# Splitting the self-attention weight load into four parts and reordering the input DMAs

A Trainium2 kernel in raw Bass, reviewed for correctness before it was run.

## The reference

~~~python
import numpy as np
import jax
import jax.numpy as jnp
def _softmax(x, axis=-1):
    return jax.nn.softmax(x, axis=axis)
def _gelu(x):
    return jax.nn.gelu(x, approximate=True)
def _silu(x):
    return jax.nn.silu(x)
def _sigmoid(x):
    return jax.nn.sigmoid(x)
def _layernorm(x, axis=-1, eps=1e-05):
    m = jnp.mean(x, axis=axis, keepdims=True)
    v = jnp.var(x, axis=axis, keepdims=True)
    return (x - m) / jnp.sqrt(v + eps)
def _scatter_add(tgt, idx, src, axis=0):
    return tgt.at[idx].add(src)
def _segment_sum(src, seg, n):
    return jax.ops.segment_sum(src, seg, n)
kernel_name = 'mk_decoder_postln_d1_seqx_r8_1de5f0'
def setup_inputs(seed: int=0):
    np.random.seed(seed)
    _w = jnp.asarray
    def _rec_inputs():
        import jax
        import jax.numpy as jnp
        _rk = jax.random.key(seed)
        x = -0.0002928 + 1 * jax.random.normal(jax.random.fold_in(_rk, 1), (4, 512, 128), jnp.float32)
        _lenS = 512 - jax.random.randint(jax.random.fold_in(_rk, 7), (4,), 0, max(1, 512 // 4) + 1, jnp.int32)
        _lenS2 = 77 - jax.random.randint(jax.random.fold_in(_rk, 8), (4,), 0, max(1, 77 // 4) + 1, jnp.int32)
        _ctx_1024P = jax.random.normal(jax.random.fold_in(_rk, 11), (4, 16, 128), jnp.float32)
        _ctx_1024c = jax.random.dirichlet(jax.random.fold_in(_rk, 511), 0.3 * jnp.ones((16,), jnp.float32), (4, 77))
        _ctx_1024t = jnp.einsum('bsk,bkd->bsd', _ctx_1024c, _ctx_1024P)
        _ctx_1024t = _ctx_1024t * jax.lax.rsqrt(jnp.mean(jnp.square(_ctx_1024t)) + 1e-12) * 0.953939
        ctx_1024 = -1.39393e-06 + 0.999914 * (_ctx_1024t + 0.3 * jax.random.normal(jax.random.fold_in(_rk, 611), (4, 77, 128), jnp.float32))
        return (x, ctx_1024)
    x, ctx_1024 = _rec_inputs()
    def _L0_attn_setup():
        import jax, jax.numpy as jnp
        import numpy as np
        NUM_HEADS = 16
        EMB = 128
        DH = 64
        B, S = (4, 256)
        key = jax.random.key(seed)
        ks = jax.random.split(key, 9)
        sc = lambda fan_in: 1.0 / np.sqrt(fan_in)
        Wq = jax.random.uniform(ks[0], (NUM_HEADS, EMB, DH), minval=-sc(EMB), maxval=sc(EMB))
        Wk = jax.random.uniform(ks[1], (NUM_HEADS, EMB, DH), minval=-sc(EMB), maxval=sc(EMB))
        Wv = jax.random.uniform(ks[2], (NUM_HEADS, EMB, DH), minval=-sc(EMB), maxval=sc(EMB))
        bq = jax.random.uniform(ks[3], (NUM_HEADS, DH), minval=-sc(EMB), maxval=sc(EMB))
        bk = jax.random.uniform(ks[4], (NUM_HEADS, DH), minval=-sc(EMB), maxval=sc(EMB))
        bv = jax.random.uniform(ks[5], (NUM_HEADS, DH), minval=-sc(EMB), maxval=sc(EMB))
        Wo = jax.random.uniform(ks[6], (NUM_HEADS * DH, EMB), minval=-sc(NUM_HEADS * DH), maxval=sc(NUM_HEADS * DH))
        bo = jax.random.uniform(ks[7], (EMB,), minval=-sc(NUM_HEADS * DH), maxval=sc(NUM_HEADS * DH))
        x = jax.random.normal(ks[8], (B, S, EMB), dtype=jnp.float32)
        return {'x': x, 'Wq': Wq, 'Wk': Wk, 'Wv': Wv, 'bq': bq, 'bk': bk, 'bv': bv, 'Wo': Wo, 'bo': bo}
    _L0_attn_all = _L0_attn_setup()
    _L0_attn_in = {k: v for k, v in _L0_attn_all.items() if k in ('Wq', 'Wk', 'Wv', 'bq', 'bk', 'bv', 'Wo', 'bo')}
    del _L0_attn_all
    def _L0_xattn_setup():
        import jax, jax.numpy as jnp
        import numpy as np
        EMBED_DIM = 128
        NUM_HEADS = 16
        DIM_K = EMBED_DIM // NUM_HEADS
        B, S = (2, 256)
        key = jax.random.key(seed)
        ks = jax.random.split(key, 7)
        scale = 1.0 / np.sqrt(EMBED_DIM)
        return {'query': jax.random.normal(ks[0], (B, S, EMBED_DIM), dtype=jnp.float32), 'key': jax.random.normal(ks[1], (B, S, EMBED_DIM), dtype=jnp.float32), 'value': jax.random.normal(ks[2], (B, S, EMBED_DIM), dtype=jnp.float32), 'Wq': jax.random.normal(ks[3], (EMBED_DIM, EMBED_DIM), dtype=jnp.float32) * scale, 'Wk': jax.random.normal(ks[4], (EMBED_DIM, EMBED_DIM), dtype=jnp.float32) * scale, 'Wv': jax.random.normal(ks[5], (EMBED_DIM, EMBED_DIM), dtype=jnp.float32) * scale, 'Wo': jax.random.normal(ks[6], (EMBED_DIM, EMBED_DIM), dtype=jnp.float32) * scale}
    _L0_xattn_all = _L0_xattn_setup()
    _L0_xattn_in = {k: v for k, v in _L0_xattn_all.items() if k in ('Wq', 'Wk', 'Wv', 'Wo')}
    del _L0_xattn_all
    def _L0_ffn_setup():
        import jax, jax.numpy as jnp
        import numpy as np
        FEATURES = 128
        D_IN = 128
        def fp8_gemm_optimized(x, input_scale, kernel, kernel_scale):
            s_in = input_scale[0]
            s_k = kernel_scale[0]
            x_q = (x.astype(jnp.float32) / s_in).astype(jnp.float8_e4m3fn)
            k_q = (kernel.astype(jnp.float32) / s_k).astype(jnp.float8_e4m3fn)
            y = jnp.dot(x_q.astype(jnp.float32), k_q.astype(jnp.float32), preferred_element_type=jnp.float32)
            return y * (s_in * s_k)
        key = jax.random.key(seed)
        kx, kk, kb = jax.random.split(key, 3)
        x = jax.random.normal(kx, (4, 1024, D_IN), dtype=jnp.float32)
        limit = np.sqrt(6.0 / (D_IN + FEATURES)).astype(np.float32)
        kernel = jax.random.uniform(kk, (D_IN, FEATURES), dtype=jnp.float32, minval=-limit, maxval=limit).astype(jnp.bfloat16)
        input_scale = jnp.ones((1,), dtype=jnp.float32)
        kernel_scale = jnp.ones((1,), dtype=jnp.float32)
        bias = jnp.zeros((FEATURES,), dtype=jnp.bfloat16)
        return {'x': x, 'kernel': kernel, 'input_scale': input_scale, 'kernel_scale': kernel_scale, 'bias': bias}
    _L0_ffn_all = _L0_ffn_setup()
    _L0_ffn_in = {k: v for k, v in _L0_ffn_all.items() if k in ('kernel', 'input_scale', 'kernel_scale', 'bias')}
    del _L0_ffn_all
    return {'x': x, 'ctx_1024': ctx_1024, 'L0_attn_Wq': _L0_attn_in['Wq'], 'L0_attn_Wk': _L0_attn_in['Wk'], 'L0_attn_Wv': _L0_attn_in['Wv'], 'L0_attn_bq': _L0_attn_in['bq'], 'L0_attn_bk': _L0_attn_in['bk'], 'L0_attn_bv': _L0_attn_in['bv'], 'L0_attn_Wo': _L0_attn_in['Wo'], 'L0_attn_bo': _L0_attn_in['bo'], 'L0_xattn_Wq': _L0_xattn_in['Wq'], 'L0_xattn_Wk': _L0_xattn_in['Wk'], 'L0_xattn_Wv': _L0_xattn_in['Wv'], 'L0_xattn_Wo': _L0_xattn_in['Wo'], 'L0_ffn_kernel': _L0_ffn_in['kernel'], 'L0_ffn_input_scale': _L0_ffn_in['input_scale'], 'L0_ffn_kernel_scale': _L0_ffn_in['kernel_scale'], 'L0_ffn_bias': _L0_ffn_in['bias']}
def reference(x, ctx_1024, L0_attn_Wq, L0_attn_Wk, L0_attn_Wv, L0_attn_bq, L0_attn_bk, L0_attn_bv, L0_attn_Wo, L0_attn_bo, L0_xattn_Wq, L0_xattn_Wk, L0_xattn_Wv, L0_xattn_Wo, L0_ffn_kernel, L0_ffn_input_scale, L0_ffn_kernel_scale, L0_ffn_bias):
    import jax
    import jax.numpy as jnp
    def _L0_attn_ref(x, Wq, Wk, Wv, bq, bk, bv, Wo, bo):
        import jax, jax.numpy as jnp
        import numpy as np
        NUM_HEADS = 16
        EMB = 128
        DH = 64
        B, S = (4, 256)
        seq_len = x.shape[1]
        q = jnp.einsum('bse,hed->bhsd', x, Wq) + bq[None, :, None, :]
        k = jnp.einsum('bse,hed->bhsd', x, Wk) + bk[None, :, None, :]
        v = jnp.einsum('bse,hed->bhsd', x, Wv) + bv[None, :, None, :]
        scores = jnp.einsum('bhsd,bhtd->bhst', q, k) / jnp.sqrt(jnp.float32(DH))
        causal = jnp.tril(jnp.ones((seq_len, seq_len), dtype=bool))
        scores = jnp.where(causal[None, None, :, :], scores, -jnp.inf)
        attn = jax.nn.softmax(scores, axis=-1)
        out = jnp.einsum('bhst,bhtd->bhsd', attn, v)
        out = out.transpose(0, 2, 1, 3).reshape(x.shape[0], seq_len, NUM_HEADS * DH)
        return out @ Wo + bo
    def _L0_xattn_ref(query, key, value, Wq, Wk, Wv, Wo):
        import jax, jax.numpy as jnp
        import numpy as np
        EMBED_DIM = 128
        NUM_HEADS = 16
        DIM_K = EMBED_DIM // NUM_HEADS
        B, S = (2, 256)
        b, s, e = query.shape
        def proj(x, W):
            y = x @ W.T
            return y.reshape(b, -1, NUM_HEADS, DIM_K).transpose(0, 2, 1, 3)
        q = proj(query, Wq)
        k = proj(key, Wk)
        v = proj(value, Wv)
        scores = jnp.einsum('bhqd,bhkd->bhqk', q, k) / jnp.sqrt(jnp.float32(DIM_K))
        attn = jax.nn.softmax(scores, axis=-1)
        x = jnp.einsum('bhqk,bhkd->bhqd', attn, v)
        x = x.transpose(0, 2, 1, 3).reshape(b, -1, e)
        return x @ Wo.T
    def _L0_ffn_ref(x, kernel, input_scale, kernel_scale, bias):
        import jax, jax.numpy as jnp
        import numpy as np
        FEATURES = 128
        D_IN = 128
        def fp8_gemm_optimized(x, input_scale, kernel, kernel_scale):
            s_in = input_scale[0]
            s_k = kernel_scale[0]
            x_q = (x.astype(jnp.float32) / s_in).astype(jnp.float8_e4m3fn)
            k_q = (kernel.astype(jnp.float32) / s_k).astype(jnp.float8_e4m3fn)
            y = jnp.dot(x_q.astype(jnp.float32), k_q.astype(jnp.float32), preferred_element_type=jnp.float32)
            return y * (s_in * s_k)
        dtype = jnp.bfloat16
        x = x.astype(dtype)
        orig_shape = x.shape
        x2 = x.reshape(-1, x.shape[-1])
        y = fp8_gemm_optimized(x2, input_scale, kernel, kernel_scale)
        y = y.astype(dtype) + bias
        return y.reshape(orig_shape[:-1] + (FEATURES,))
    x = _layernorm(x + _L0_attn_ref(x, L0_attn_Wq, L0_attn_Wk, L0_attn_Wv, L0_attn_bq, L0_attn_bk, L0_attn_bv, L0_attn_Wo, L0_attn_bo), axis=-1)
    x = _layernorm(x + _L0_xattn_ref(x, ctx_1024, ctx_1024, L0_xattn_Wq, L0_xattn_Wk, L0_xattn_Wv, L0_xattn_Wo), axis=-1)
    x = _layernorm(x + _L0_ffn_ref(x, L0_ffn_kernel, L0_ffn_input_scale, L0_ffn_kernel_scale, L0_ffn_bias), axis=-1)
    return x
_drawn_inputs = setup_inputs
def setup_inputs(seed=0):
    import zlib
    import numpy as np
    out = dict(_drawn_inputs(seed))
    spreads = {'L0_ffn_bias': (0.0, 0.1)}
    factors = {'L0_attn_Wq': 2.947, 'L0_attn_Wk': 2.939, 'L0_attn_bq': 8.0, 'L0_attn_bk': 8.0}
    for name, (base, spread) in spreads.items():
        noise = np.random.default_rng([zlib.crc32(name.encode()), seed]).standard_normal(out[name].shape)
        drawn = base * np.exp(spread * noise) if base else spread * noise
        out[name] = jnp.asarray(drawn.astype(out[name].dtype))
    for name, factor in factors.items():
        out[name] = (out[name] * factor).astype(out[name].dtype)
    return out
~~~

## The kernel before

This version passed the check below.

Parts that the change does not touch are left out, as marked.

~~~python
import numpy as np
import concourse.bass as bass
from concourse import mybir
from contextlib import ExitStack
B, S, E = 4, 512, 128
H, D = 16, 64
T = 128
NT = S // T
PAIRS = H // 2
UNITS = PAIRS * B
HALF = [slice(0, D), slice(D, 2 * D)]
def self_attention(nc, banks, attn_t, xT, w_qkv, b_qk, causal, ident_f, later, later_in):
    f32, f32r, bf16 = mybir.dt.float32, mybir.dt.float32r, mybir.dt.bfloat16
    ALU, ACT, AX = mybir.AluOpType, mybir.ActivationFunctionType, mybir.AxisListType
    ctx = ExitStack()
    with ctx:
        sb = lambda name, shape, dt=f32: ctx.enter_context(nc.sbuf_tensor(name, shape, dt))
        sem = lambda name: ctx.enter_context(nc.semaphore(name))
        x_t = sb("x_t", [128, B * S])
        x_hi = sb("x_hi", [128, B * S], f32r)
        x_lo = sb("x_lo", [128, B * S], f32r)
        w_all = sb("w_all", [128, PAIRS, 3, 2 * D])
        w_hi = sb("w_hi", [128, PAIRS, 2, 2 * D], f32r)
        w_lo = sb("w_lo", [128, PAIRS, 2, 2 * D], f32r)
        bias_qk = sb("bias_qk", [128, 2, PAIRS])
        neg_mask = sb("neg_mask", [128, S])
        unused = sb("unused", [128, 2, S], bf16)
        ident_r = sb("ident_r", [128, 128])
        ones64 = sb("ones64", [128, D])
        ones_r = sb("ones_r", [128, 128], f32r)
        q_hi, q_lo, k_hi, k_lo = (sb(n, [128, 3, S], f32r) for n in ("q_hi", "q_lo", "k_hi", "k_lo"))
        v_nat = sb("v_nat", [128, 4, NT, 2 * D])
        neg_max = sb("neg_max", [128, 2, NT, 128])
        shift = sb("shift", [128, 2, S], f32r)
        probs = sb("probs", [128, 2, 2560])
        p_sum = sb("p_sum", [128, 2, 2, S - T])
        ln_sum = sb("ln_sum", [128, S])
        r_near = sb("r_near", [128, S])
        r_neg = sb("r_neg", [128, S])
        st = banks[:, 0:2, :]
        mx = banks[:, 2:4, :]
        aux = [banks[:, 4, :], banks[:, 5, :]]
        o_ps = banks[:, 6, :]
        su = banks[:, 7, :]
        x_in = [sem(f"x_in{b}") for b in range(B)]
        w_in, w_rest_in, const_in = sem("w_in"), sem("w_rest_in"), sem("const_in")
        x_hi_out, x_lo_out, w_hi_out, w_lo_out, filled = (
            sem("x_hi_out"), sem("x_lo_out"), sem("w_hi_out"), sem("w_lo_out"), sem("filled"))
        v_part, qk_part = sem("v_part"), sem("qk_part")
        q_done, k_done, v_done, rows_done = sem("q_done"), sem("k_done"), sem("v_done"), sem("rows_done")
        max_done, st_done, o_done, sum_done = sem("max_done"), sem("st_done"), sem("o_done"), sem("sum_done")
        qh_out, kh_out, v_out, rows_out, exp_out = (
            sem("qh_out"), sem("kh_out"), sem("v_out"), sem("rows_out"), sem("exp_out"))
        ln_out, near_out = sem("ln_out"), sem("near_out")
        ql_out, kl_out, max_out, err_out, neg_out, o_out = (
            sem("ql_out"), sem("kl_out"), sem("max_out"), sem("err_out"), sem("neg_out"), sem("o_out"))
        masked, added, summed = sem("masked"), sem("added"), sem("summed")
        CONSTS = 16 * 3
        AT, STEP = (0, 1024, 1792, 1792 + 256), (512, 384, 384, 384)
        GROUPS = (((0, 0),), ((1, 0),), ((2, 0), (3, 256)))
        FILLS = (((3, 0),), ((2, 0),), ((1, 0), (0, 256)))
        def has(v):
            return 0 <= v < UNITS
        def place(v):
            return v // PAIRS, v % PAIRS
        def p_of(v, j, h, lo, hi):
            at = AT[j] + h * STEP[j]
            return probs[:, v % 2, at + lo:at + hi]
        block = ctx.enter_context(nc.Block())
        @block.tensor
        def _(pe):
            mm = nc.tensor.matmul
            def maxima(v, k):
                if k == 0:
                    pe.wait_ge(qh_out, v + 1)
                    pe.wait_ge(kh_out, v + 1)
                    if v:
                        pe.wait_ge(rows_out, v)
                if v or k:
                    pe.wait_ge(max_out, 3 * v + k)
                for i, at in FILLS[k]:
                    n = (i + 1) * T
                    for h in (0, 1):
                        last = mm(mx[:, h, at:at + n], q_hi[HALF[h], v % 3, i * T:(i + 1) * T], k_hi[HALF[h], v % 3, 0:n],
                                  start=True, stop=True)
                last.then_inc(max_done, 1)
            def scores(v, g):
                par = v % 3
                if g == 0:
                    pe.wait_ge(ql_out, v + 1)
                    pe.wait_ge(kl_out, v + 1)
                if v or g:
                    pe.wait_ge(exp_out, 3 * v + g)
                for j, at in GROUPS[g]:
                    ks, n = slice(j * T, (j + 1) * T), S - j * T
                    for c, (k, q) in enumerate(((k_hi, q_hi), (k_hi, q_lo), (k_lo, q_hi))):
                        for h in (0, 1):
                            mm(st[:, h, at:at + n], k[HALF[h], par, ks], q[HALF[h], par, j * T:S],
                               start=(c == 0), stop=False)
                    if g == 0:
                        pe.wait_ge(rows_out, v + 1)
                    for h in (0, 1):
                        last = mm(st[:, h, at:at + n], ones_r[HALF[h], :], shift[HALF[h], v % 2, j * T:S],
                                  start=False, stop=True)
                last.then_inc(st_done, 1)
            def rows(v):
                pe.wait_ge(max_out, 3 * v + 3)
                for i in range(NT):
                    for h in (0, 1):
                        last = nc.tensor.transpose(mx[:, h, i * D:(i + 1) * D], neg_max[HALF[h], v % 2, i, :],
                                                   ident_r[HALF[h], HALF[h]])
                last.then_inc(rows_done, 1)
            def sums(v):
                pe.wait_ge(summed, v + 1)
                if has(v + 3):
                    pe.wait_ge(v_out, v + 4)
                elif v:
                    pe.wait_ge(o_out, v)
                for h in (0, 1):
                    mm(su[HALF[h], 0:T], ones64[:, :], p_of(v, 0, h, 0, T), start=True, stop=True)
                for h in (0, 1):
                    last = mm(su[HALF[h], T:S], ones64[:, :], p_sum[:, v % 2, h, :], start=True, stop=True)
                last.then_inc(sum_done, 1)
            def weigh(v):
                pe.wait_ge(masked, 3 * v + 3)
                for j in range(NT):
                    for h in (0, 1):
                        last = mm(o_ps[HALF[h], j * T:S], v_nat[:, v % 4, j, HALF[h]], p_of(v, j, h, 0, S - j * T),
                                  start=(j == 0), stop=(j == NT - 1))
                last.then_inc(o_done, 1)
            def values(v, part):
                b, p = place(v)
                if part == 0:
                    if v >= 4:
                        pe.wait_ge(o_out, v - 3)
                    if p == 0:
                        pe.wait_ge(x_in[b], 16)
                else:
                    pe.wait_ge(v_part, 2 * v + 2)
                for i in (0, 1):
                    for h in (0, 1):
                        at, tile = (h + part) % 2, 2 * ((h + part) % 2) + i
                        last = mm(banks[:, 6 + at, i * T:(i + 1) * T],
                                  x_t[HALF[h], b * S + tile * T:b * S + (tile + 1) * T], w_all[HALF[h], p, 2, :],
                                  start=(part == 0 and i == 0), stop=(part == 1), skip_group_check=True)
                        if part == 0 and i == 1:
                            last.then_inc(v_part, 1)
                        if part == 1 and i == 1:
                            last.then_inc(v_done, 1)
            def project(v, part):
                b, p = place(v)
                xs = slice(b * S, (b + 1) * S)
                if part == 0:
                    if b == 0:
                        pe.wait_ge(w_lo_out, p + 1)
                    if p == 0:
                        pe.wait_ge(x_lo_out, b + 1)
                    if v:
                        pe.wait_ge(ql_out, v)
                        pe.wait_ge(kl_out, v)
                else:
                    pe.wait_ge(qk_part, 2 * v + 2)
                for c, (w, x) in enumerate(((w_hi, x_hi), (w_hi, x_lo), (w_lo, x_hi))):
                    for h in (0, 1):
                        qk = (h + part) % 2
                        last = mm(aux[qk], w[HALF[h], p, qk, :], x[HALF[h], xs],
                                  start=(part == 0 and c == 0), stop=(part == 1 and c == 2))
                        if part == 0 and c == 2:
                            last.then_inc(qk_part, 1)
                        if part == 1 and c == 2:
                            last.then_inc((q_done, k_done)[qk], 1)
            def slot(u):
                if has(u):
                    scores(u, 0)
                if has(u + 1):
                    maxima(u + 1, 0)
                if has(u + 2):
                    project(u + 2, 0)
                    values(u + 2, 0)
                if has(u):
                    scores(u, 1)
                if u == -2:
                    project(u + 2, 1)
                if has(u + 1):
                    maxima(u + 1, 1)
                if has(u + 2):
                    values(u + 2, 1)
                if has(u + 2) and u > -2:
                    project(u + 2, 1)
                if has(u):
                    scores(u, 2)
                if has(u + 1):
                    maxima(u + 1, 2)
                if has(u - 1):
                    sums(u - 1)
                    weigh(u - 1)
                if has(u + 1):
                    rows(u + 1)
            pe.wait_ge(w_in, 16)
            pe.wait_ge(const_in, CONSTS)
            pe.wait_ge(filled, 1)
            for u in range(-2, UNITS + 1):
                if u == -1:
                    pe.wait_ge(w_rest_in, 16)
                slot(u)
        @block.scalar
        def _(act):
            act.preload_act_table_set("natural_log_exp_and_others")
            def split_x(b):
                act.wait_ge(x_in[b], 16)
                nc.scalar.copy(x_hi[:, b * S:(b + 1) * S], x_t[:, b * S:(b + 1) * S]).then_inc(x_hi_out, 1)
            def exponentials(v, g):
                act.wait_ge(st_done, 3 * v + g + 1)
                j, n = GROUPS[g][0][0], STEP[g]
                nc.scalar.activation(probs[:, v % 2, AT[j]:AT[j] + 2 * n].rearrange("p (h s) -> p h s", h=2),
                                     st[:, :, 0:n], ACT.Exp, scale=D ** -0.5).then_inc(exp_out, 1)
            def slot(u):
                if has(u):
                    act.wait_ge(rows_done, u + 1)
                    nc.scalar.copy(shift[:, u % 2, :].rearrange("p (i h q) -> p h i q", i=NT, h=2),
                                   mx[:, :, 0:2 * T].rearrange("p h (i q) -> p h i q", i=NT)).then_inc(rows_out, 1)
                    exponentials(u, 0)
                    exponentials(u, 1)
                if has(u + 2):
                    v = u + 2
                    p = place(v)[1]
                    act.wait_ge(v_done, 2 * v + 2)
                    nc.scalar.copy(v_nat[:, v % 4, :, :].rearrange("p (k i) d -> p k (i d)", k=2),
                                   banks[:, 6:8, 0:2 * T]).then_inc(v_out, 1)
                    for w, (done, dst, out) in enumerate(((q_done, q_hi, qh_out), (k_done, k_hi, kh_out))):
                        act.wait_ge(done, v + 1)
                        nc.scalar.activation(dst[:, v % 3, :], aux[w], ACT.Identity,
                                             bias=bias_qk[:, w, p:p + 1]).then_inc(out, 1)
                if has(u):
                    exponentials(u, 2)
                if has(u - 1):
                    act.wait_ge(sum_done, u)
                    nc.scalar.activation(ln_sum[:, :], su, ACT.Ln).then_inc(ln_out, 1)
                    act.wait_ge(ln_out, u)
                    if u >= 2:
                        act.wait_ge(neg_out, u - 1)
                    nc.scalar.activation(r_near[:, :], ln_sum[:, :], ACT.Exp, scale=-1.0).then_inc(near_out, 1)
            split_x(0)
            act.wait_ge(const_in, CONSTS)
            for u in range(-2, UNITS + 1):
                slot(u)
                if u % PAIRS == 2 and u // PAIRS + 1 < B:
                    split_x(u // PAIRS + 1)
        @block.vector
        def _(dve):
            V = nc.vector
            def split_x(b):
                dve.wait_ge(x_hi_out, b + 1)
                xs = slice(b * S, (b + 1) * S)
                V.tensor_tensor(x_lo[:, xs], x_t[:, xs], x_hi[:, xs].bitcast(f32), ALU.subtract).then_inc(x_lo_out, 1)
            def maxima(v, k):
                if k == 0 and v >= 2:
                    dve.wait_ge(rows_done, v - 1)
                dve.wait_ge(max_done, 3 * v + k + 1)
                for i, at in FILLS[k]:
                    n = (i + 1) * T
                    for h in (0, 1):
                        last = V.tensor_tensor_reduce(
                            out=unused[:, h, at:at + n], in0=mx[:, h, at:at + n], in1=neg_mask[:, S - n:S], scale=-1.0,
                            scalar=3.0e38, op0=ALU.add, op1=ALU.min, accum_out=neg_max[:, v % 2, i, h * D:h * D + 1])
                last.then_inc(max_out, 1)
            def low_half(v, w):
                p = place(v)[1]
                ready, hi, lo, out = ((qh_out, q_hi, q_lo, ql_out), (kh_out, k_hi, k_lo, kl_out))[w]
                dve.wait_ge(ready, v + 1)
                V.scalar_tensor_tensor(
                    out=lo[:, v % 3, :], in0=aux[w], scalar=bias_qk[:, w, p:p + 1],
                    in1=hi[:, v % 3, :].bitcast(f32), op0=ALU.add, op1=ALU.subtract).then_inc(out, 1)
            def slot(u):
                if has(u + 1):
                    maxima(u + 1, 0)
                    maxima(u + 1, 1)
                if has(u + 2):
                    low_half(u + 2, 0)
                if has(u + 1):
                    maxima(u + 1, 2)
                if has(u + 2):
                    low_half(u + 2, 1)
                if has(u - 1):
                    b, p = place(u - 1)
                    dve.wait_ge(near_out, u)
                    V.tensor_tensor(su, su, r_near[:, :], ALU.mult).then_inc(err_out, 1)
                    dve.wait_ge(err_out, u)
                    if u >= 2:
                        dve.wait_ge(o_out, u - 1)
                    V.scalar_tensor_tensor(out=r_neg[:, :], in0=su, scalar=2.0, in1=r_near[:, :],
                                           op0=ALU.subtract, op1=ALU.mult).then_inc(neg_out, 1)
                    dve.wait_ge(neg_out, u)
                    dve.wait_ge(o_done, u)
                    V.scalar_tensor_tensor(out=attn_t[:, p, b * S:(b + 1) * S], in0=o_ps, scalar=-1.0,
                                           in1=r_neg[:, :], op0=ALU.mult, op1=ALU.mult).then_inc(o_out, 1)
            split_x(0)
            dve.wait_ge(const_in, CONSTS)
            dve.wait_ge(filled, 1)
            for u in range(-2, UNITS + 1):
                slot(u)
                if u % PAIRS == 2 and u // PAIRS + 1 < B:
                    split_x(u // PAIRS + 1)
        @block.gpsimd
        def _(pool):
            def split_w(p):
                if p == 0:
                    pool.wait_ge(w_in, 16)
                elif p == 1:
                    pool.wait_ge(w_rest_in, 16)
                qk = w_all[:, p, 0:2, :]
                nc.gpsimd.tensor_copy(w_hi[:, p, :, :], qk).then_inc(w_hi_out, 1)
                pool.wait_ge(w_hi_out, p + 1)
                nc.gpsimd.tensor_tensor(w_lo[:, p, :, :], qk, w_hi[:, p, :, :].bitcast(f32),
                                        ALU.subtract).then_inc(w_lo_out, 1)
            def causal(blk, pattern):
                return nc.gpsimd.affine_select(out=blk, in_=blk, compare_op=ALU.is_ge, fill=0.0, base=0,
                                               pattern=pattern + [[1, T]], channel_multiplier=-1)
            def slot(u):
                if u + 3 < PAIRS:
                    split_w(u + 3)
                if not has(u):
                    return
                p, acc = probs[:, u % 2, :], p_sum[:, u % 2, :, :]
                heads = lambda j, lo, hi: p[:, AT[j]:AT[j] + 2 * STEP[j]].rearrange(
                    "p (h s) -> p h s", h=2)[:, :, lo:hi] if j < 3 else p[:, AT[2]:AT[2] + 2 * STEP[2]].rearrange(
                    "p (h s) -> p h s", h=2)[:, :, 256 + lo:256 + hi]
                for j in (0, 1):
                    pool.wait_ge(exp_out, 3 * u + j + 1)
                    causal(heads(j, 0, T), [[0, 2]]).then_inc(masked, 1)
                pool.wait_ge(masked, 3 * u + 2)
                if u >= 2:
                    pool.wait_ge(sum_done, u - 1)
                nc.gpsimd.tensor_tensor(acc[:, :, :], heads(0, T, S), heads(1, 0, S - T), ALU.add).then_inc(added, 1)
                pool.wait_ge(exp_out, 3 * u + 3)
                for j in (2, 3):
                    last = causal(heads(j, 0, T), [[0, 2]])
                last.then_inc(masked, 1)
                pool.wait_ge(masked, 3 * u + 3)
                pool.wait_ge(added, 2 * u + 1)
                nc.gpsimd.tensor_tensor(acc[:, :, T:], acc[:, :, T:], heads(2, 0, 2 * T), ALU.add).then_inc(added, 1)
                pool.wait_ge(added, 2 * u + 2)
                nc.gpsimd.tensor_tensor(acc[:, :, 2 * T:], acc[:, :, 2 * T:], heads(3, 0, T), ALU.add).then_inc(summed, 1)
            split_w(0)
            nc.gpsimd.memset(ones64[:, :], 1.0)
            nc.gpsimd.memset(ones_r[:, :].bitcast(f32), 1.0)
            nc.gpsimd.memset(neg_max[:, :, :, :], 0.0).then_inc(filled, 1)
            for u in range(-2, UNITS):
                slot(u)
        @block.sync
        def _(sp):
            sp.dma_start(w_all[:, 0, :, :], w_qkv[:, 0, :, :]).then_inc(w_in, 16)
            for b in range(B):
                sp.dma_start(x_t[:, b * S:(b + 1) * S], xT[:, b * S:(b + 1) * S]).then_inc(x_in[b], 16)
                if b == 0:
                    sp.dma_start(bias_qk[:, :, :], b_qk).then_inc(const_in, 16)
                    sp.dma_start(neg_mask[:, :], causal).then_inc(const_in, 16)
                    sp.dma_start(ident_r[:, :], ident_f).then_inc(const_in, 16)
                    sp.dma_start(w_all[:, 1:, :, :], w_qkv[:, 1:, :, :]).then_inc(w_rest_in, 16)
            for dst, src in later:
                sp.dma_start(dst, src).then_inc(later_in, 16)
HX, DK = 16, 8
C = 77
F = 128
EPS = 1e-5
GROUP = [slice(32 * g, 32 * g + 32) for g in range(4)]
USES = {
    "n0": "b y0 y2 y3 t1 q1 t3 q3 r2 o10 z0 r3 z1 o20 p21 u2 p30 o30 u3 x1 f1 x2 x3",
    "n1": "y1 t0 q0 r0 t2 q2 r1 p00 o00 p01 o01 p10 u0 p11 o11 u1 p20 x0 f0 o21 z2 p31 o31 z3 f2 f3",
    "x0": "k m00 m03 m05 m11 m14 m17 m20 s01 m24 s02 m27 m31 m32 s11 m34 s20 s13 s21 s30 s23 s32 s33",
    "x1": "v m01 m04 m07 m13 m16 s00 m21 m23 s02 s03 m30 s10 m33 s12 m35 s13 m37 s22 s23 s31 s33",
    "x2": "m02 m10 m06 m12 m15 s00 s01 m22 m25 m26 s03 s10 s11 s12 s20 m36 s21 s22 s30 s31 s32",
}
AT = {(piece, bank): k for bank, uses in USES.items() for k, piece in enumerate(uses.split())}
BANK = {}
for _piece, _bank in AT:
    BANK.setdefault(_piece, []).append(_bank)
def rest_of_layer(nc, banks, attn_t, consts, consts_in, x_nat, out):
    wo_s, bo_s, bv_s, ctx_s, wx_s, mask_s, sel_s, id_f, id_b, fk_s, sc_s, fb_s = consts
    f32, f32r, bf16, i32 = mybir.dt.float32, mybir.dt.float32r, mybir.dt.bfloat16, mybir.dt.int32
    ALU, ACT, AX = mybir.AluOpType, mybir.ActivationFunctionType, mybir.AxisListType
    ctx = ExitStack()
    with ctx:
        sb = lambda name, shape, dt=f32: ctx.enter_context(nc.sbuf_tensor(name, shape, dt))
        sem = lambda name: ctx.enter_context(nc.semaphore(name))
        fkq = sb("fkq", [128, F], bf16)
        sc_r = sb("sc_r", [128, 2])
        sc_p = sb("sc_p", [128, 1])
        halves = sb("halves", [128, NT])
        bias_bc = sb("bias_bc", [128, E])
        neg_sel = sb("neg_sel", [128, 4, C], f32r)
        kx_hi = sb("kx_hi", [128, B, 4, C], f32r)
        kx_lo = sb("kx_lo", [128, B, 4, C], f32r)
        v2_s = sb("v2_s", [C, B, E])
        vx = sb("vx", [C, B, 8, 2, 32])
        x_s = sb("x_s", [128, B, NT, E])
        y_out = sb("y_out", [128, B, NT, E])
        r_s = sb("r_s", [128, B, NT, E])
        xn = sb("xn", [128, B, NT, E])
        stats_s = sb("stats", [128, B, NT, 6])
        mv = sb("mv", [128, B, NT, 2])
        var_e = sb("var_e", [128, B, NT])
        rstd = sb("rstd", [128, B, NT])
        x_t = sb("x_t2", [128, S])
        q_hi = sb("q2_hi", [128, 3, S], f32r)
        q_lo = sb("q2_lo", [128, 3, S], f32r)
        top = sb("top", [128, 2, NT, 128])
        shift = sb("shift2", [128, 2, S], f32r)
        p_t = sb("p_t", [C, 4, 4, S])
        o_t = sb("o_t", [128, 2, S])
        rs = sb("rs", [128, 2, 2 * NT * 4])
        o_n = sb("o_n", [128, NT, E])
        on_t = sb("on_t", [128, S])
        x_b = sb("x_b", [128, S], bf16)
        qv = sb("qv", [128, S])
        qm = sb("qm", [128, S])
        xq = sb("xq", [128, 2, S], bf16)
        xq_t = sb("xq_t", [128, S], bf16)
        y_b = sb("y_b", [128, S], bf16)
        place = {"n0": banks[:, 0, :], "n1": banks[:, 1, :], "x0": banks[:, 2:4, :], "x1": banks[:, 4:6, :],
                 "x2": banks[:, 6:8, :]}
        flat = lambda t, b: t[:, b, :, :].rearrange("p i e -> p (i e)")
        filled, taken = ({bank: sem(f"{bank}_{n}") for bank in USES} for n in ("filled", "taken"))
        x_nat_in, stored = sem("x_nat_in"), sem("stored")
        bias_out, kx_hi_out, v2_out, fk_out, zeroed, vx_out, xb_out, prep, sel_out = (
            sem(n + "_x") for n in "bias_out kx_hi_out v2_out fk_out zeroed vx_out xb_out prep sel_out".split())
        (stats_out, mv_out, var_out, pow_out, norm_out, hi_out, cast_out, rs_out, v_out, quant, quant_out, sum_out,
         r_out) = (
            sem(n + "_x") for n in """stats_out mv_out var_out pow_out norm_out hi_out cast_out rs_out v_out quant
            quant_out sum_out r_out""".split())
        LOADS = 16 * len(consts)
        NORMS = "10 11 12 13 20 21 30 22 23 31 32 33".split()
        norm_at = lambda l, b: NORMS.index(f"{l}{b}")
        def wait_filled(eng, piece, bank=None):
            bank = bank or BANK[piece][0]
            eng.wait_ge(filled[bank], AT[piece, bank] + 1)
        def wait_taken(eng, piece, bank=None):
            bank = bank or BANK[piece][0]
            eng.wait_ge(taken[bank], AT[piece, bank] + 1)
        block = ctx.enter_context(nc.Block())
        @block.sync
        def _(sp):
            sp.dma_start(x_s[:, :, :, :], x_nat).then_inc(x_nat_in, 16)
            for b in range(B):
                sp.wait_ge(norm_out, norm_at(3, b) + 1)
                sp.dma_start(out[b, :, :, :], y_out[:, b, :, :]).then_inc(stored, 16)
            sp.wait_ge(stored, 16 * B)
        @block.tensor
        def _(pe):
            mm = nc.tensor.matmul
            def claim(piece, bank=None):
                bank = bank or BANK[piece][0]
                if AT[piece, bank]:
                    pe.wait_ge(taken[bank], AT[piece, bank])
                return place[bank], filled[bank]
            def four(dst, lhs, rhs, done, transpose=False):
                for i in range(NT):
                    sl = slice(i * T, (i + 1) * T)
                    if transpose:
                        last = nc.tensor.transpose(dst[:, sl], lhs(i), rhs)
                    else:
                        last = mm(dst[:, sl], lhs(i), rhs, start=True, stop=True)
                last.then_inc(done, 1)
            def bias():
                dst, done = claim("b")
                for p in range(PAIRS):
                    last = mm(dst[:, 0:E], bv_s[:, p:p + 1].broadcast_to([128, 128]), wo_s[:, p, :],
                              start=(p == 0), stop=(p == PAIRS - 1))
                last.then_inc(done, 1)
            def context():
                dst, done = claim("k")
                mm(dst[:, 0, 0:B * C], wx_s[:, 1, :], ctx_s[:, :, :].rearrange("p b k -> p (b k)"),
                   start=True, stop=True).then_inc(done, 1)
                dst, done = claim("v")
                for b in range(B):
                    last = mm(dst[0:C, 0, b * E:(b + 1) * E], ctx_s[:, b, :], wx_s[:, 2, :], start=True, stop=True)
                last.then_inc(done, 1)
            def y(b):
                dst, done = claim(f"y{b}")
                for i in range(NT):
                    at = b * S + i * T
                    for p in range(PAIRS):
                        last = mm(dst[:, i * T:(i + 1) * T], attn_t[:, p, at:at + T], wo_s[:, p, :],
                                  start=(p == 0), stop=(p == PAIRS - 1))
                last.then_inc(done, 1)
            def t(b):
# ... lines 487 to 506 left out
            def s(b, k):
# ... lines 508 to 511 left out
                for c, (lhs, rhs) in enumerate(((kx_hi, q_hi), (kx_hi, q_lo), (kx_lo, q_hi), (neg_sel, shift))):
                    for g in range(4):
                        dst, done = pairs[g // 2]
                        ins = mm(dst[0:C, g % 2, :], lhs[GROUP[g], k, :] if c == 3 else lhs[GROUP[g], b, k, :],
                                 rhs[GROUP[g], b % (2 if c == 3 else 3), :], start=(c == 0), stop=(c == 3))
                        if c == 3 and g % 2:
                            ins.then_inc(done, 1)
            def p(b, part):
# ... lines 520 to 562 left out
        def _(act):
# ... lines 564 to 580 left out
            def s(b, k, half):
                bank = BANK[f"s{b}{k}"][half]
                if b and half == 0 and k % 2 == 0:
                    wait_filled(act, f"p{b - 1}{k // 2}")
                wait_filled(act, f"s{b}{k}", bank)
# ... lines 586 to 628 left out
        def _(pool):
            P = nc.gpsimd
            heads = vx[:, :, :, :, :].rearrange("k b t a c -> k (b t) a c")
            values = v2_s[:, :, :].rearrange("k b (t a d) -> k (b t) a d", t=8, a=2)
            def norm(l, b):
                n = norm_at(l, b)
                pool.wait_ge(var_out, n + 1)
                P.tensor_tensor(rstd[:, b, :], var_e[:, b, :], halves[:, :], ALU.pow).then_inc(pow_out, 1)
                pool.wait_ge(pow_out, n + 1)
                for i in range(NT):
                    last = P.tensor_scalar((y_out if l == 3 else xn)[:, b, i, :], r_s[:, b, i, :], mv[:, b, i, 0:1],
# ... lines 640 to 643 left out
            P.memset(vx[:, :, :, :, :], 0.0).then_inc(zeroed, 1)
            pool.wait_ge(x_nat_in, 16)
            pool.wait_ge(bias_out, 1)
            for b in range(B):
                P.tensor_tensor(x_s[:, b, :, :], x_s[:, b, :, :], bias_bc[:, :].unsqueeze(1).broadcast_to([128, NT, E]),
                                ALU.add).then_inc(xb_out, 1)
            pool.wait_ge(zeroed, 3)
            for a in (0, 1):
                last = P.memset(heads[:, :, a, 16 + 8 * a:24 + 8 * a], 1.0)
            last.then_inc(zeroed, 1)
            pool.wait_ge(zeroed, 4)
            wait_taken(pool, "v")
            for a in (0, 1):
                P.tensor_copy(heads[:, :, a, 8 * a:8 * a + DK], values[:, :, a, :]).then_inc(vx_out, 1)
# ... lines 658 to 660 left out
        def _(dve):
            V = nc.vector
# ... lines 663 to 713 left out
            def m(b, k):
                i, part = divmod(k, 2)
                bank = BANK[f"m{b}{k}"][0]
                if b >= 2 and k == 0:
                    wait_filled(dve, f"r{b - 2}")
                wait_filled(dve, f"m{b}{k}")
# ... lines 720 to 723 left out
            def o(b, part):
# ... lines 725 to 730 left out
                dve.wait_ge(rs_out, 2 * b + part + 1)
                if b and part == 0:
                    wait_filled(dve, f"u{b - 1}")
                V.tensor_tensor(
# ... lines 735 to 772 left out
_INS = ["xT", "w_qkv", "b_qk", "b_v", "causal", "ident", "x_nat", "wo", "b_o", "ctx_t", "w_x", "row_mask",
        "row_sel", "ident_f", "ffn_k", "scales", "ffn_b"]
def program(nc, a, out):
    ctx = ExitStack()
    with ctx:
        banks = ctx.enter_context(nc.psum_tensor("banks", [128, 8, 512], mybir.dt.float32))
        attn_t = ctx.enter_context(nc.sbuf_tensor("attn_t", [128, PAIRS, B * S], mybir.dt.float32))
        f32, bf16 = mybir.dt.float32, mybir.dt.bfloat16
        consts, later = [], []
        for name, shape, dt in (("wo", [128, PAIRS, E], f32), ("b_o", [128, E], f32), ("b_v", [128, PAIRS], f32),
                                ("ctx_t", [128, B, C], f32), ("w_x", [128, 4, E], f32), ("row_mask", [128, 4], f32),
                                ("row_sel", [128, 4], f32), ("ident_f", [128, 128], f32),
                                ("ident", [128, 128], bf16), ("ffn_k", [128, F], bf16), ("scales", [128, 2], f32),
                                ("ffn_b", [128, F], bf16)):
            t = ctx.enter_context(nc.sbuf_tensor(name + "_s", shape, dt))
            consts.append(t)
            later.append((t[tuple(slice(None) for _ in shape)], a[name]))
        consts_in = ctx.enter_context(nc.semaphore("consts_in"))
        self_attention(nc, banks, attn_t, a["xT"], a["w_qkv"], a["b_qk"], a["causal"], a["ident_f"], later, consts_in)
        rest_of_layer(nc, banks, attn_t, consts, consts_in, a["x_nat"], out)
def kernel(**inputs):
    import concourse.bacc as bacc
    from concourse.bass_utils import run_bass_kernel_spmd as run
    g = {k: np.asarray(v) for k, v in inputs.items()}
    pairs = lambda w: w.transpose(1, 0, 2).reshape(E, PAIRS, 2 * D).transpose(1, 0, 2)
    x = g["x"]
    bf = g["L0_ffn_kernel"].dtype
    mask = np.zeros((T, S), np.float32)
    mask[:, S - T:] = np.where(np.arange(T)[None] > np.arange(T)[:, None], -3.0e38, 0.0)
    lay = {
        "xT": x.reshape(B * S, E).T,
        "w_qkv": np.stack([pairs(g["L0_attn_W" + n]) for n in "qkv"], 2).transpose(1, 0, 2, 3),
        "b_qk": np.stack([g["L0_attn_b" + n].reshape(PAIRS, 2 * D).T for n in "qk"], 1),
        "b_v": g["L0_attn_bv"].reshape(PAIRS, 2 * D).T,
        "causal": mask,
        "ident": np.eye(128).astype(bf),
        "x_nat": x.reshape(B, NT, T, E).transpose(2, 0, 1, 3),
        "wo": g["L0_attn_Wo"].reshape(PAIRS, 2 * D, E).transpose(1, 0, 2),
        "b_o": np.broadcast_to(g["L0_attn_bo"], (128, E)),
        "ctx_t": g["ctx_1024"].transpose(2, 0, 1),
        "w_x": np.stack([g["L0_xattn_W" + n].T for n in "qkvo"], 1),
        "row_mask": np.tile(np.repeat(np.eye(4, dtype=np.float32), DK, 0), (4, 1)),
        "row_sel": -np.tile(np.eye(32, 4, dtype=np.float32), (4, 1)),
        "ident_f": np.eye(128, dtype=np.float32),
        "ffn_k": g["L0_ffn_kernel"],
        "scales": np.broadcast_to(np.stack([g["L0_ffn_input_scale"], g["L0_ffn_kernel_scale"]], 1), (128, 2)),
# ... lines 819 to 822 left out
    a = {k: nc.dram_tensor(k, lay[k].shape, mybir.dt.from_np(lay[k].dtype), kind="ExternalInput").ap() for k in _INS}
    out = nc.dram_tensor("out", (B, T, NT, E), mybir.dt.float32, kind="ExternalOutput").ap()
# ... lines 825 to 828 left out
~~~

## The change

The attention phase used to load pair 0's Q/K/V weights first and then the other seven pairs in one large DMA, alongside all four batches of x. This version loads the weights in four pieces (pairs 0, 1, 2–3, 4–7), each with its own semaphore, so the tensor engine and the GpSimd splitter wait only for the pairs that they are about to use. The sync engine now sends batch 0 of x first. It holds back the last weight piece, the later x batches and the constants of the second phase until the earlier weights have landed, so that start-up data gets the DMA bandwidth.

~~~diff
--- before.py
+++ after.py
@@ -42,9 +42,9 @@
         aux = [banks[:, 4, :], banks[:, 5, :]]
         o_ps = banks[:, 6, :]
         su = banks[:, 7, :]
         x_in = [sem(f"x_in{b}") for b in range(B)]
-        w_in, w_rest_in, const_in = sem("w_in"), sem("w_rest_in"), sem("const_in")
+        w_in, const_in = [sem(f"w_in{n}") for n in range(4)], sem("const_in")
         x_hi_out, x_lo_out, w_hi_out, w_lo_out, filled = (
             sem("x_hi_out"), sem("x_lo_out"), sem("w_hi_out"), sem("w_lo_out"), sem("filled"))
         v_part, qk_part = sem("v_part"), sem("qk_part")
         q_done, k_done, v_done, rows_done = sem("q_done"), sem("k_done"), sem("v_done"), sem("rows_done")
@@ -54,8 +54,9 @@
         ln_out, near_out = sem("ln_out"), sem("near_out")
         ql_out, kl_out, max_out, err_out, neg_out, o_out = (
             sem("ql_out"), sem("kl_out"), sem("max_out"), sem("err_out"), sem("neg_out"), sem("o_out"))
         masked, added, summed = sem("masked"), sem("added"), sem("summed")
+        W_PARTS = {0: 0, 1: 1, 2: 2, 4: 3}
         CONSTS = 16 * 3
         AT, STEP = (0, 1024, 1792, 1792 + 256), (512, 384, 384, 384)
         GROUPS = (((0, 0),), ((1, 0),), ((2, 0), (3, 256)))
         FILLS = (((3, 0),), ((2, 0),), ((1, 0), (0, 256)))
@@ -195,14 +196,14 @@
                     sums(u - 1)
                     weigh(u - 1)
                 if has(u + 1):
                     rows(u + 1)
-            pe.wait_ge(w_in, 16)
+            pe.wait_ge(w_in[0], 16)
             pe.wait_ge(const_in, CONSTS)
             pe.wait_ge(filled, 1)
             for u in range(-2, UNITS + 1):
-                if u == -1:
-                    pe.wait_ge(w_rest_in, 16)
+                if u > -2 and u + 2 in W_PARTS:
+                    pe.wait_ge(w_in[W_PARTS[u + 2]], 16)
                 slot(u)
         @block.scalar
         def _(act):
             act.preload_act_table_set("natural_log_exp_and_others")
@@ -303,12 +304,10 @@
                     split_x(u // PAIRS + 1)
         @block.gpsimd
         def _(pool):
             def split_w(p):
-                if p == 0:
-                    pool.wait_ge(w_in, 16)
-                elif p == 1:
-                    pool.wait_ge(w_rest_in, 16)
+                if p in W_PARTS:
+                    pool.wait_ge(w_in[W_PARTS[p]], 16)
                 qk = w_all[:, p, 0:2, :]
                 nc.gpsimd.tensor_copy(w_hi[:, p, :, :], qk).then_inc(w_hi_out, 1)
                 pool.wait_ge(w_hi_out, p + 1)
                 nc.gpsimd.tensor_tensor(w_lo[:, p, :, :], qk, w_hi[:, p, :, :].bitcast(f32),
@@ -348,16 +347,26 @@
             for u in range(-2, UNITS):
                 slot(u)
         @block.sync
         def _(sp):
-            sp.dma_start(w_all[:, 0, :, :], w_qkv[:, 0, :, :]).then_inc(w_in, 16)
-            for b in range(B):
+            def weights(n):
+                p = [p for p in W_PARTS if W_PARTS[p] == n][0]
+                to = min([q for q in W_PARTS if q > p], default=PAIRS)
+                sp.dma_start(w_all[:, p:to, :, :], w_qkv[:, p:to, :, :]).then_inc(w_in[n], 16)
+            def x_of(b):
                 sp.dma_start(x_t[:, b * S:(b + 1) * S], xT[:, b * S:(b + 1) * S]).then_inc(x_in[b], 16)
-                if b == 0:
-                    sp.dma_start(bias_qk[:, :, :], b_qk).then_inc(const_in, 16)
-                    sp.dma_start(neg_mask[:, :], causal).then_inc(const_in, 16)
-                    sp.dma_start(ident_r[:, :], ident_f).then_inc(const_in, 16)
-                    sp.dma_start(w_all[:, 1:, :, :], w_qkv[:, 1:, :, :]).then_inc(w_rest_in, 16)
+            x_of(0)
+            weights(0)
+            sp.dma_start(bias_qk[:, :, :], b_qk).then_inc(const_in, 16)
+            sp.dma_start(neg_mask[:, :], causal).then_inc(const_in, 16)
+            sp.dma_start(ident_r[:, :], ident_f).then_inc(const_in, 16)
+            weights(1)
+            weights(2)
+            sp.wait_ge(w_in[2], 16)
+            weights(3)
+            sp.wait_ge(w_in[3], 16)
+            for b in range(1, B):
+                x_of(b)
             for dst, src in later:
                 sp.dma_start(dst, src).then_inc(later_in, 16)
 HX, DK = 16, 8
 C = 77
~~~

## The check

The check is the build for the chip, then a run in the instruction-level simulator with its race detector on. The run must end, and the outputs must be finite and agree with the reference within bounds. The ways it can end:

A. it passes
B. a data race: two accesses to the same memory (SBUF, PSUM or DRAM) that nothing orders, a PSUM bank conflict among them
C. a semaphore race: a wait that different increments can meet, or an increment or clear that is not ordered with a wait and can change what the wait sees
D. deadlock or hang: instructions wait on each other for ever, whether the build finds the cycle, the simulator stops, or the run times out
E. NaN or inf turns up in an output or on the way
F. wrong values: finite, but they differ from the reference by more than the check allows
G. a read of memory that was never written or still holds another tile's data, or an access out of bounds
H. the build refuses the kernel: no space, an operand or instruction that the hardware rules do not allow, or a check of the builder such as low-precision accumulation
I. the chip stops the program with an error

## The review, before the run

The edit touches one buffer's fill (`w_all`), its semaphores, and the issue order on the sync queue. No tile, PSUM bank or compute instruction changes.

**Piece boundaries.** `W_PARTS = {0: 0, 1: 1, 2: 2, 4: 3}`. In `weights(n)`, `to` is the next key, or `PAIRS` through `default=PAIRS`.
- The slices are 0:1, 1:2, 2:4 and 4:8. All eight pairs are covered once, with no overlap.
- Source and destination use the same `p:to` slice, so shapes agree. The unit dimension of `0:1` is harmless, and partitions remain outermost.
- The comprehension's `p` has its own scope and does not disturb the assignment.

**w_all, DMA write against the GpSimd read.** `split_w(p)` waits when `p in W_PARTS`.
- Calls come in the order 0, then `u + 3` = 1 to 7.
- Pair 3 relies on the wait on `w_in[2]` made at pair 2. Pairs 5 to 7 rely on `w_in[3]` at pair 4. Both are earlier on the same queue, and each piece covers those pairs.

**w_all, DMA write against the TensorE read.** `values` reads `w_all[HALF[h], p, 2, :]` directly, so `w_lo_out` alone is not the intended guard.
- The preamble waits for `w_in[0]`.
- `u > -2 and u + 2 in W_PARTS` fires at u = -1 (part 1), u = 0 (part 2) and u = 2 (part 3), each before `slot(u)`.
- Slot u works on pair u+2: pair 3 at u = 1 follows the part 2 wait, and pairs 5 to 7 follow part 3.
- For u+2 ≥ 8 the pair index wraps to weights already waited for, and no key matches again.

**w_hi and w_lo.** `project` still waits `w_lo_out, p + 1` while b == 0. GpSimd still produces the pairs in order.

**Semaphore counts.** Each `w_in[n]` receives exactly one increment of 16 and every wait on it is for 16. No two DMAs share one, so a partial count cannot satisfy a wait. `const_in` still gets three DMAs against `CONSTS` = 48. Each `x_in[b]` gets one DMA. The `later` list is unchanged against `LOADS`. The old names `w_in` as a scalar and `w_rest_in` have no remaining user in the function, which is shown whole. The total rises by two, to about 40 in this phase, far below 256.

**Deadlock.** The sync engine's new waits, `sp.wait_ge(w_in[2], 16)` and `sp.wait_ge(w_in[3], 16)`, each follow the issue of the DMA that meets them. Neither depends on a compute engine. The delayed `x_of(1..3)` therefore always issue, and `split_x(1)` on ScalarE after slot 2 only waits longer. No cycle can form.

**x_t.** The batches are disjoint column ranges. ScalarE and TensorE wait on `x_in[b]`. VectorE is ordered through `x_hi_out`. Sending x before the weights removes no guard.

**Lost accidental ordering.** The old wait on `w_rest_in` at u = -1 also delayed units 2 and up.
- Banks 6 and 7 at `values(1..3, 0)` carry no direct `v_out` wait. `project(v, 0)` before them waits `ql_out, v`, which follows `qh_out`. ScalarE issues that after its `v_nat` copy.
- Banks 4 and 5 are guarded by `ql_out` and `kl_out`.
- Banks 2 and 3 are guarded by `max_out` and `rows_out`, and banks 0 and 1 by `exp_out`.

None of these leans on weight arrival.

**Numerics and memory.** The arithmetic and SBUF allocation are unchanged. Every weight is written before it is read.

**Least trusted place.** This is the TensorE condition `u + 2 in W_PARTS`, since an off-by-one there would let `values` read a pair still in flight. The numbers above close it.

Chances: A 95%, B 1.5%, C 1%, D 0.5%, E 0.3%, F 0.5%, G 0.5%, H 0.5%, I 0.2%.

Forecast: A

## The result

The version passed the check. It also gave the right result on a Trainium2 chip.

## Why

The change mainly touches one data path: eight weight pairs arrive in `w_all` in four DMAs, GpSimd splits the Q and K parts, and TensorE reads the V part.

**Coverage.** With `W_PARTS = {0: 0, 1: 1, 2: 2, 4: 3}`, `weights(n)` moves `w_all[:, p:to, :, :]` for 0:1, 1:2, 2:4 and 4:8. Every pair is written once. Had `default=PAIRS` been a smaller number, the last pairs would never have been filled, and `split_w` would have read unwritten memory (not run).

**GpSimd reads.** `split_w(p)` runs for p = 0, then for p = 1 to 7 as `split_w(u + 3)` from u = -2 to u = 4. It waits on `w_in[W_PARTS[p]]` at p = 0, 1, 2 and 4. Pairs 3 and 5 to 7 lie in parts already waited for on the same queue. This is the guard that carries most weight: without the wait at p = 4, GpSimd could read pair 4 while part 3 is in flight.

**TensorE reads.** `values` takes `w_all[HALF[h], p, 2, :]` directly. Its explicit guard is `if u > -2 and u + 2 in W_PARTS`, which fires at u = -1, 0 and 2, before the slots that first read pairs 1, 2 and 4.

A second chain covers the same reads. In each slot `project(u + 2, 0)` stands before `values(u + 2, 0)`. For b == 0 it waits for `w_lo_out, p + 1`, and GpSimd raises that count only after its own wait on the part. So the explicit TensorE waits repeat an order that already follows from GpSimd. No run leaves them out.

**Semaphores.** Parts 0, 1 and 2 are issued with no wait among them, so they can be in flight together. Each has its own semaphore, which gets 16 and is waited on for 16. The Trainium skill's page "DMA: Bandwidth & Descriptors" says that engines finish independently and that a count shared by DMAs in flight can be reached before the earlier one has fully landed. One semaphore for all parts, waited on at 16, 32 and so on, would have invited that (not run). `const_in` is shared by three DMAs, but every wait asks for all 48.

**No cycle.** In the sync engine's code, `weights(2)` stands before `sp.wait_ge(w_in[2], 16)`, and `weights(3)` before `sp.wait_ge(w_in[3], 16)`. Neither wait needs a compute engine, so `x_of(1)` to `x_of(3)` always follow. Had a wait been placed above its own DMA, the sync engine would have stopped there for good. With part 3 withheld, GpSimd would then have stopped at `split_w(4)` (not run).

**Late x batches.** Batch 1 is first touched by `split_x(1)` after slot 2, under `x_in[1]` on ScalarE and then `x_hi_out` on VectorE. TensorE waits for `x_lo_out, b + 1` and `x_in[b]` when p == 0. A later arrival only delays these engines.

The passing check and the correct chip result agree with this reading. They do not show whether the new order is faster, nor which of the doubled guards is needed.

## On a chip

A simulator pass leaves open the order in which DMA data really lands on a chip. The DMA page describes engines that finish independently, and the code answers with one semaphore per weight part. The run on the Trainium2 chip gave the right result, though how many times it was run is not shown.

## The review in hindsight

The forecast was right. The deciding steps were the trip count of the waits ("fires at u = -1 (part 1), u = 0 (part 2) and u = 2 (part 3)") together with the GpSimd order, the check of one 16-count per semaphore, and the check that each sync-engine wait follows its own DMA.

There are two real flaws. The review named `u + 2 in W_PARTS` as the least trusted place, "since an off-by-one there would let `values` read a pair still in flight". That overlooks the chain through `pe.wait_ge(w_lo_out, p + 1)`: `project` precedes `values` in the slot, and GpSimd produces that count only after waiting on the part. The GpSimd wait in `split_w` deserved the attention instead.

It also said that the old `w_rest_in` wait "delayed units 2 and up". That wait stood before `slot(-1)`, whose `project(u + 2, 0)` is unit 1 and whose `maxima(u + 1, 0)` is unit 0, so it delayed units 1 and up and unit 0 from its maxima on.

## What to carry to other kernels

When one load is cut into pieces, check that the slices cover the whole range, and list for each consumer the trip at which it first reads each piece. Give each piece that may be in flight with others its own semaphore, as the skill's DMA page advises, or wait only for the full total. Where an issuing queue waits between DMAs, confirm that each wait stands after the DMA that meets it and needs nothing that an engine does only after its own wait on a later DMA. Follow indirect chains too: they show which guard actually carries the order.
